# A change to a kernel

A Trainium2 kernel in raw Bass. Each change is traced through the code before it is run; then its result is given, and at the end why.

## The inputs

From the reference program:

~~~python
kernel_name = 'mk_adj_preln_d4_adj_r2_8f47ef'
~~~

The reference program's inputs, by name, type and shape:

~~~text
x: float32 [16, 512, 128]
adj: float32 [512, 512]
L0_gnn_W1: float32 [256, 128]
L0_gnn_b1: float32 [256]
L0_gnn_g1: float32 [256]
L0_gnn_be1: float32 [256]
L0_gnn_W2: float32 [128, 256]
L0_gnn_b2: float32 [128]
L0_gnn_g2: float32 [128]
L0_gnn_be2: float32 [128]
L1_gnn_Wg0: float32 [128, 128]
L1_gnn_bg0: float32 [128]
L1_gnn_Wg1: float32 [128, 128]
L1_gnn_bg1: float32 [128]
L1_gnn_Wih: float32 [4, 512, 128]
L1_gnn_Whh: float32 [4, 512, 128]
L1_gnn_bih: float32 [4, 512]
L1_gnn_bhh: float32 [4, 512]
L2_gnn_alpha_train: float32 [512]
L2_gnn_w: float32 [128, 128]
L2_gnn_d: float32 [128]
L2_gnn_fc_in_w: float32 [128, 128]
L2_gnn_fc_in_b: float32 [128]
L3_gnn_W1: float32 [128, 256]
L3_gnn_W2: float32 [256, 512]
L3_gnn_W3: float32 [512, 128]
~~~

## The kernel

This version passes the check below. Parts that the changes do not touch are left out, as marked.

~~~python
import numpy as np
def graph_stack_kernel(nc, d):
    import concourse.bass as bass
    from concourse import mybir
    from concourse.alu_op_type import AluOpType as ALU
    from contextlib import ExitStack, contextmanager
    from math import comb
# ... lines 8 to 20 stand in the diff
    DT = 1.0 / STEPS
    PAIRS = B // 2
    QUADS = B // 4
    I_, F_, G_, O_ = range(GATES)
    KB = 3
    KI = (STEPS + KB) // KB
    assert KB * KI == STEPS + 1
    rows = {}
    at = 0
    for name, n in (("bih", 4 * SKIPS), ("bhh", 4 * SKIPS), ("b1", C1), ("g1", C1), ("be1", C1), ("b2", 1),
                    ("g2", 1), ("be2", 1), ("bg1", 1), ("alpha", NT), ("d", 1), ("fcb", 1)):
# ... lines 32 to 37 stand in the diff
        nc.tensor.matmul(out, w[0], m[0], start=first, stop=False)
        nc.tensor.matmul(out, w[0], m[1], start=False, stop=False)
        return nc.tensor.matmul(out, w[1], m[0], start=False, stop=last)
    with ExitStack() as top:
        def sb(ctx, name, shape, dt=f32, side=None):
            return ctx.enter_context(nc.sbuf_tensor(name, shape, dt, side=side))
        def sb2(ctx, name, shape, side=None):
# ... lines 45 to 47 left out
        def sem(ctx, name):
            in_stage.append(nc.alloc_semaphore(name=name, num=windows[0][len(in_stage)]))
            return in_stage[-1]
# ... lines 51 to 57 left out
        bank = [top.enter_context(nc.psum_tensor(f"bank{i}", [P, 512], f32)) for i in range(8)]
        X = sb(top, "X", [P, B, NT, D])
        adj = sb(top, "adj", [P, NT, N])
        ident = sb(top, "ident", [P, P])
        ones = sb(top, "ones", [P, P])
        vec = sb(top, "vec", [P, NVEC])
        lstm_bias = sb(top, "lstm_bias", [P, 4 * SKIPS])
# ... lines 65 to 72 left out
        XN = [sb(top, f"XN{s}", [P, NT, D]) for s in range(2)]
        HN = [sb2(top, f"HN{s}", [P, NT, D]) for s in range(2)]
# ... lines 75 to 81 left out
        def wait_apart(eng, semaphore, value):
            eng.wait_ge(semaphore, value)
            for engine, passed in s_passed:
                if engine is eng:
                    eng.sem_inc(passed, 1)
# ... lines 87 to 97 left out
        def ln_stats(dve, ln, q, of=None):
# ... lines 99 to 123 left out
        def ln_apply(act, ln, s, q, of=None):
# ... lines 125 to 131 left out
        def ln_split(eng, ln, s, q, used=None, used_at=None):
            if used is not None:
                eng.wait_ge(used, used_at)
            wait_apart(eng, ln.xn_ready[s], q + 1)
            eng.tensor_copy(HN[s][0][:], XN[s][:]).then_inc(ln.hi_ready[s], 1)
            eng.wait_ge(ln.hi_ready[s], q + 1)
            eng.tensor_tensor(HN[s][1][:], XN[s][:], as_f32(HN[s][0][:]), ALU.subtract).then_inc(ln.ready[s], 1)
# ... lines 139 to 158 left out
        def ln_split_all(pool, ln, used, per=1):
# ... lines 160 to 171 left out
        def aggregate(out, h, matT):
            for m in range(NT):
# ... lines 174 to 189 stand in the diff
        Wg1 = sb2(l1, "Wg1", [P, D])
        l0 = l1.enter_context(ExitStack())
        W1T = sb2(l0, "W1T", [P, C1 * P])
        W2T = sb(l0, "W2T", [P, C1, D])
        H1 = sb(l0, "H1", [P, C1, B, N])
# ... lines 195 to 202 left out
        AhT = sb2(l0a, "AhT", [P, NT, N])
# ... lines 204 to 216 stand in the diff
            dstd = sb(c, "dstd", [P, NT])
            dinv2 = sb(c, "dinv2", [P, 2, NT])
            dinv = dinv2[:, 0]
            s_A = [sem(c, f"adj_rows_loaded_{t}") for t in range(NT)]
            s_x = [sem(c, f"x_loaded_{k}") for k in range(QUADS + 1)]
# ... lines 222 to 246 stand in the diff
            s_agg = sem(c, "l0_aggregated")
# ... lines 248 to 252 left out
            WARM = 24
# ... lines 254 to 281 stand in the diff
                nc.gpsimd.memset(ones[:], 1.0).then_inc(s_const, 1)
                nc.gpsimd.memset(eps_col[:], EPS).then_inc(s_const, 1)
# ... lines 284 to 304 stand in the diff
                with pool.Fori(0, PAIRS - 2) as q:
                    ln_split(pool, ln, 1, q + 1, s_agg, 2 * q + 2)
                    ln_split(pool, ln, 0, q + 2, s_agg, 2 * q + 3)
# ... lines 308 to 340 stand in the diff
                def pair(q, first, left):
                    for s in range(2):
                        b = 2 * q + s
                        pe.wait_ge(s_alo, b + 1)
                        for h in range(C1):
                            pe.wait_ge(s_h1, C1 * b + h + 1)
                            products(bank[2 + 2 * s + h][:], (W1T[0][:, h * P:(h + 1) * P], W1T[1][:, h * P:(h + 1) * P]),
# ... lines 348 to 389 stand in the diff
                def h1(q, s):
                    b = 2 * q + s
                    for h in range(C1):
                        wait_apart(act, s_w1, C1 * b + h + 1)
                        out = H1[:, h, bass.ds(b, 1)].rearrange("p a n -> p (a n)")
                        nc.scalar.activation(out, bank[2 + 2 * s + h][:], ACT.Identity, bias=col("b1", h)).then_inc(s_h1, 1)
                def pair(q, first, left):
# ... lines 397 to 406 left out
                    if left >= 3:
                        ln_std(act, ln, q + 3)
                act.sem_inc(s_h1, FREE)
                ln_std(act, ln, 1)
                ln_apply(act, ln, 0, 1)
                agg_hi(0, 0)
# ... lines 413 to 425 stand in the diff
                    nc.vector.scalar_tensor_tensor(out=deg[:, u:u + 1], in0=rowsum[:, u:u + 1], scalar=1.0, in1=bank[u][:, 0:1],
                                                   op0=ALU.add, op1=ALU.add).then_inc(s_deg, 1)
                dve.wait_ge(s_dstd, 1)
# ... lines 429 to 451 stand in the diff
                ln_rstd(dve, ln, 1)
                def agg_lo(q, s):
                    dve.wait_ge(s_ahi, 2 * q + s + 1)
                    nc.vector.tensor_tensor(AG[s][1][:], bank[s][:], as_f32(AG[s][0][:]), ALU.subtract).then_inc(s_alo, 1)
# ... lines 456 to 472 left out
                agg_lo(0, 0)
# ... lines 474 to 483 stand in the diff
                nc.vector.tensor_scalar(bias_g1[:], bank[6][:], col("bg1"), None, ALU.mult)
                dve.wait_ge(s_x[3], 16)
                dve.wait_ge(s_x[4], 16)
                all_pairs(dve, pair)
        l0a.close()
        with stage() as c:
            Y1 = [sb(c, f"Y1_{s}", [P, C1, N]) for s in range(4)]
            s_mv = sem(c, "bn1_mv_ready")
            s_std = sem(c, "bn1_std_ready")
            s_sc = sem(c, "bn1_scale_ready")
# ... lines 494 to 512 stand in the diff
                act.wait_ge(s_mv, 1)
                nc.scalar.activation(bn_std[:, 0:C1], bn[:, 0:C1, 1], ACT.Sqrt, bias=eps_col[:]).then_inc(s_std, 1)
                act.wait_ge(s_sc, 4)
                def bn1(b):
                    if b >= 4:
                        act.wait_ge(s_w2, b - 3)
# ... lines 519 to 531 stand in the diff
                    last = nc.vector.bn_aggr(bn[:, h], st1[:, h].rearrange("p b k -> p (b k)"))
                last.then_inc(s_mv, 1)
                dve.wait_ge(s_std, 1)
                nc.vector.reciprocal(bn_rstd[:, 0:C1], bn_std[:, 0:C1]).then_inc(s_sc, 1)
                dve.wait_ge(s_sc, 1)
                g, be = rows["g1"][0], rows["be1"][0]
                nc.vector.tensor_tensor(bn_scale[:, 0:C1], bn_rstd[:, 0:C1], vec[:, g:g + C1], ALU.mult).then_inc(s_sc, 1)
                dve.wait_ge(s_sc, 2)
                nc.vector.tensor_tensor(bn_shift[:, 0:C1], bn[:, 0:C1, 0], bn_scale[:, 0:C1], ALU.mult).then_inc(s_sc, 1)
                dve.wait_ge(s_sc, 3)
                nc.vector.tensor_tensor(bn_shift[:, 0:C1], vec[:, be:be + C1], bn_shift[:, 0:C1], ALU.subtract).then_inc(s_sc, 1)
                def out2(b):
                    dve.wait_ge(s_w2, b + 1)
# ... lines 545 to 567 stand in the diff
                    for h in range(C1):
# ... lines 569 to 576 stand in the diff
            s_std = sem(c, "bn2_std_ready")
            s_sc = sem(c, "bn2_scale_ready")
            s_y = sem(c, "bn2_applied")
            s_t = sem(c, "bn2_transposed")
            s_x = sem(c, "l0_x_added")
            ln = LN(c, "first_l1")
            block = c.enter_context(nc.Block())
            @block.scalar
            def _(act):
                act.wait_ge(s_mv, 1)
                nc.scalar.activation(bn_std[:, C1:C1 + 1], bn[:, C1, 1:2], ACT.Sqrt, bias=eps_col[:]).then_inc(s_std, 1)
                act.wait_ge(s_sc, 4)
                def normed(i):
                    for s in range(4):
                        b = 4 * i + s
                        wait_apart(act, s_t, b + 1)
                        nc.scalar.activation(Y2[s][:], H1[:, 0, bass.ds(b, 1)].rearrange("p a n -> p (a n)"), ACT.Identity,
                                             bias=bn_shift[:, C1:C1 + 1], scale=bn_scale[:, C1:C1 + 1]).then_inc(s_y, 1)
                with act.Fori(0, QUADS - 1) as i:
                    normed(i)
                ln_std(act, ln, 0)
                normed(QUADS - 1)
                ln_apply(act, ln, 0, 0)
                ln_apply(act, ln, 1, 0)
            @block.tensor
            def _(pe):
                pe.sem_inc(s_t, 4)
                with pe.Fori(0, QUADS) as i:
                    for s in range(4):
                        b = 4 * i + s
                        pe.wait_ge(s_y, b + 1)
                        pe.wait_ge(s_x, b + 1)
                        for t in range(NT):
                            last = nc.tensor.transpose(bank[s][:, t * P:(t + 1) * P], Y2[s][:, t * P:(t + 1) * P], ident[:])
                        last.then_inc(s_t, 1)
# ... lines 612 to 618 left out
                nc.vector.tensor_tensor(bn_scale[:, C1:C1 + 1], bn_rstd[:, C1:C1 + 1], col("g2"), ALU.mult).then_inc(s_sc, 1)
# ... lines 620 to 622 left out
                nc.vector.tensor_tensor(bn_shift[:, C1:C1 + 1], col("be2"), bn_shift[:, C1:C1 + 1], ALU.subtract).then_inc(s_sc, 1)
# ... lines 624 to 757 left out
            def _(pool):
                ln_split_all(pool, ln, s_a1)
                pool.wait_ge(s_alpha, 1)
                nc.gpsimd.tensor_scalar(alpha_half[:], alpha_half[:], 0.5 * DT, None, ALU.mult).then_inc(s_alpha, 1)
                pool.wait_ge(s_alpha, 2)
                nc.gpsimd.tensor_scalar(diag_col[:], alpha_half[:], -1.0, 1.0 - DT, ALU.mult, ALU.add).then_inc(s_alpha, 1)
                pool.wait_ge(s_alpha, 3)
                for t in range(NT):
                    nc.gpsimd.tensor_scalar(Pn[:, t], adj[:, t], alpha_half[:, t:t + 1], None, ALU.mult).then_inc(s_Pn, 1)
                    nc.gpsimd.tensor_scalar(Pdiag[:, t], ident[:], diag_col[:, t:t + 1], None, ALU.mult).then_inc(s_Pn, 1)
                for t in range(NT):
                    blk = Pn[:, t, t * P:(t + 1) * P]
                    pool.wait_ge(s_Pn, 2 * t + 2)
                    nc.gpsimd.tensor_tensor(blk, blk, Pdiag[:, t], ALU.add).then_inc(s_Pn, 1)
                for t in range(NT):
                    pool.wait_ge(s_Pn, 2 * NT + t + 1)
                    nc.gpsimd.tensor_copy(Pns[0][:, t], Pn[:, t]).then_inc(s_Pnhi, 1)
                for t in range(NT):
                    pool.wait_ge(s_Pnhi, t + 1)
                    nc.gpsimd.tensor_tensor(Pns[1][:, t], Pn[:, t], as_f32(Pns[0][:, t]), ALU.subtract)
# ... lines 778 to 876 left out
        def Q(i):
            return ident[:] if i == 0 else C[:, STEPS + 1 - i, 2]
# ... lines 879 to 881 left out
        def fill_bank(i):
# ... lines 883 to 895 stand in the diff
# ... lines 896 to 899 left out
            gate_g = [sb(c, f"lstm_gate_g_{s}", [P, N]) for s in range(2)]
# ... lines 901 to 906 left out
            s_x = [sem(c, f"lstm_x_split_{s}") for s in range(2)]
# ... lines 908 to 915 left out
            block = c.enter_context(nc.Block())
# ... lines 917 to 923 left out
            def _(pool):
                def split_x(w, i, t, s):
                    n = w.done(i, t)
                    hi, lo = (w.view(part) for part in slot(w, i, t, s))
# ... lines 928 to 970 left out
            def _(pe):
# ... lines 972 to 975 left out
                def chain_step(i):
# ... lines 977 to 981 left out
                    if i == 0:
                        last = nc.tensor.matmul(out[:, 2 * D:3 * D], wTd[:], wT[:], start=True, stop=True)
                    elif i < STEPS:
                        last = nc.tensor.matmul(out[:, 2 * D:3 * D], Q(i), Q(1), start=True, stop=True)
                    last.then_inc(s_chain, 1)
                def beside_p1(k):
# ... lines 988 to 999 stand in the diff
                def turn(w, i):
                    for n, (t, s) in enumerate(w.steps):
                        last_order = w.before.order(-1) if i == 0 and t == 0 and w.before else w.order(t - 1)
                        x = slot(w, i, t, s)
                        pe.wait_ge(s_x[s], w.done(i, t) + 1)
# ... lines 1005 to 1059 left out
            def _(dve):
# ... lines 1061 to 1100 left out
                def split_PT(u):
# ... lines 1102 to 1104 left out
                    nc.vector.tensor_tensor(PT[1][:, u], bank[1 + 4 * (u % 2)][:], as_f32(PT[0][:, u]), ALU.subtract).then_inc(s_PTlo, 1)
# ... lines 1106 to 1109 left out
                def beside_p1(k):
# ... lines 1111 to 1120 stand in the diff
                        nc.vector.tensor_reduce(p1[:], Pn[:], AX.X, ALU.add).then_inc(s_p1, 1)
                    elif k == 6 + STEPS:
# ... lines 1123 to 1126 left out
                nc.vector.tensor_scalar(fcb_all[:], ones[:], col("fcb"), None, ALU.mult)
# ... lines 1128 to 1136 left out
        def placed(name, shape, at, dt=f32r):
# ... lines 1138 to 1141 left out
        WqT = (WqT_hi, WqT_lo)
        W_raw, W_split, at = [], [], P2T_at
        for name, shape in (("W1s", [P, H3A * P]), ("W2s", [P, H3A, H3B * P]), ("W3s", [P, H3B, D])):
            hi, at = placed(name + "_hi", shape, at)
            W_raw.append(placed(name + "_raw", shape, at, f32)[0])
            lo, at = placed(name + "_lo", shape, at)
# ... lines 1148 to 1154 left out
        with stage() as c:
# ... lines 1156 to 1171 left out
            s_adj = sem(c, "adj_loaded_again")
# ... lines 1173 to 1179 stand in the diff
            s_yhi = sem(c, "l2_y_hi_ready")
            s_ylo = sem(c, "l2_y_lo_ready")
            s_w = sem(c, "l2_w_done")
# ... lines 1183 to 1192 left out
            block = c.enter_context(nc.Block())
# ... lines 1194 to 1196 left out
            def power(n):
# ... lines 1198 to 1208 stand in the diff
            def _(pe):
                def h_turn(b):
                    pe.wait_ge(s_hx, b - H_EARLY + 1)
                    for t in range(NT):
                        last = nc.tensor.transpose(h_bank(b)[:, t * P:(t + 1) * P], H[:, b, t * P:(t + 1) * P], ident[:])
# ... lines 1214 to 1256 left out
                def quad(g, more):
# ... lines 1258 to 1261 left out
                    w(2 * g + 1, 0)
# ... lines 1263 to 1275 stand in the diff
                            pe.wait_ge(s_t1, NT * g + t - 1)
                        apply_cube(t, Z).then_inc(s_r1, 1)
                    if more:
                        y(2 * g + 2, 1)
                    else:
                        pe.wait_ge(ln.ready[0], PAIRS + 2)
                        pe.wait_ge(s_Tlo, NT)
# ... lines 1283 to 1303 left out
            def _(act):
# ... lines 1305 to 1313 left out
                def quad(g, more):
# ... lines 1315 to 1325 left out
                    if more:
                        ln_std(act, ln, q + 3)
# ... lines 1328 to 1336 stand in the diff
                        act.wait_ge(s_w3, 48)
                        for raw, (hi, lo) in zip(W_raw, W_split):
                            nc.scalar.activation(hi[:], raw[:], ACT.Copy).then_inc(s_w3hi, 1)
                    if more:
# ... lines 1341 to 1360 left out
            def _(pool):
                def residual(g, j):
                    pool.wait_ge(s_we, 2 + NT * (4 * g + j) + NT)
                    nc.gpsimd.tensor_tensor(WF[:, 0, j].rearrange("p t f -> p (t f)"), WF[:, 0, j].rearrange("p t f -> p (t f)"),
                                            X[:, bass.ds(4 * g + j, 1)].rearrange("p a t f -> p (a t f)"), ALU.add).then_inc(s_wx, 1)
                def quad(g, more):
                    for h in range(2):
                        q = 2 * g + h
# ... lines 1369 to 1374 stand in the diff
                ln_split(pool, ln, 1, 0)
                ln_split(pool, ln, 0, 1, s_y, KB)
                pool.wait_ge(s_adj, 16)
                for t in range(NT):
# ... lines 1379 to 1384 stand in the diff
                    nc.gpsimd.tensor_tensor(lo[:], raw[:], as_f32(hi[:]), ALU.subtract)
            @block.vector
            def _(dve):
                def y_lo(q, s):
                    for k in range(KB):
                        dve.wait_ge(s_yhi, KB * (2 * q + s) + k + 1)
# ... lines 1391 to 1400 left out
                def quad(g, more):
# ... lines 1402 to 1418 left out
                    for t in range(NT):
# ... lines 1420 to 1428 stand in the diff
                        y_lo(2 * g + 2, 1)
                    dve.wait_ge(s_wx, 4 * g + 4)
                    for t in range(NT):
                        dve.wait_ge(s_r2, NT * g + t + 1)
                        nc.vector.tensor_tensor(X[:, bass.ds(4 * g, 4), t], bank[6 + t % 2][:].rearrange("p (b f) -> p b f", b=4),
                                                WF[:, 0, :, t], ALU.add).then_inc(s_xo, 1)
# ... lines 1435 to 1496 left out
        with stage() as c:
# ... lines 1498 to 1674 left out
            def _(pool):
                ln_split_all(pool, ln, s_u1)
# ... lines 1677 to 1740 left out
            @block.sync
            def _(sp):
# ... lines 1743 to 1762 stand in the diff
~~~

## The check

Each version is built for the chip and then run in the instruction-level simulator with its race detector on. The run must end, and the outputs must be finite and agree with the reference within bounds. A version can fail by a data race, a semaphore race, a deadlock, NaN or inf, wrong values, a read of memory that it has not written, or a refusal by the build. The simulator fills memory that was never written with NaN and refuses most reads of bytes that still belong to an earlier tile.

## Change 1, to the kernel above

~~~diff
--- before.py
+++ after.py
@@ -8,13 +8,12 @@
     ACT = mybir.ActivationFunctionType
     AX = mybir.AxisListType
     f32, f32r = mybir.dt.float32, mybir.dt.float32r
-    B, N, D = d["x"].shape
-    P = 128
-    NT = N // P
-    C1 = d["L0_gnn_W1"].shape[0] // P
-    H3A = d["L3_gnn_W1"].shape[1] // P
-    H3B = d["L3_gnn_W2"].shape[1] // P
-    SKIPS = d["L1_gnn_Wih"].shape[0]
+    P, B, NT, D = d["x"].shape
+    N = NT * P
+    C1 = d["L0_W1T"].shape[1] // P
+    H3A = d["L3_W1"].shape[1] // P
+    H3B = d["L3_W2"].shape[2] // P
+    SKIPS = d["L1_WihT"].shape[1]
     GATES = 4
     EPS = 1e-5
     STEPS = 8
@@ -32,6 +31,7 @@
         rows[name] = (at, n)
         at += n
     NVEC = at
+    assert d["vectors"].shape == (P, NVEC)
     def as_f32(ap):
         return ap.bitcast(f32)
     def products(out, w, m, first, last):
@@ -174,16 +174,18 @@
                 last = products(out, (h[0][:, m], h[1][:, m]), (matT[0][:, m], matT[1][:, m]), m == 0, m == NT - 1)
             return last
         lstm = top.enter_context(ExitStack())
-        w_n = sb(lstm, "w_n", [P, D])
+        wT = sb(lstm, "wT", [P, D])
         fc_n = sb(lstm, "fc_n", [P, D])
         WihT_at = nc.sbuf_base
         WihT = sb2(lstm, "WihT", [P, SKIPS, GATES * D])
         WhhT = sb2(lstm, "WhhT", [P, SKIPS - 1, GATES * D])
-        wih_raw = nc.alloc_sbuf_tensor_at("Wih_raw", [P, SKIPS, GATES, P], f32, offset=WihT_at + 4 * SKIPS * GATES * D)
-        whh_raw = nc.alloc_sbuf_tensor_at("Whh_raw", [P, SKIPS - 1, GATES, P], f32,
+        wih_raw = nc.alloc_sbuf_tensor_at("Wih_raw", [P, SKIPS, GATES * D], f32, offset=WihT_at + 4 * SKIPS * GATES * D)
+        whh_raw = nc.alloc_sbuf_tensor_at("Whh_raw", [P, SKIPS - 1, GATES * D], f32,
                                           offset=WihT_at + 4 * (3 * SKIPS - 1) * GATES * D)
         l1 = lstm.enter_context(ExitStack())
+        AT_at = nc.sbuf_base
         AT = sb2(l1, "AT", [P, NT, N])
+        AT_raw = nc.alloc_sbuf_tensor_at("AT_raw", [P, NT, N], f32, offset=AT_at + 4 * NT * N)
         bias_g0 = sb(l1, "bias_g0", [P, NT, D])
         bias_g1 = sb(l1, "bias_g1", [P, N])
         Wg0 = sb(l1, "Wg0_hi_lo", [P, 2, D], f32r)
@@ -204,13 +206,10 @@
         with stage() as c:
             AG = [sb2(c, f"AG{s}", [P, N]) for s in range(2)]
             As = H1[:, 0, 0:NT]
-            vrows = sb(c, "vrows", [NVEC, P])
+            w1n = sb(c, "w1n", [P, C1 * P])
+            wgn = sb(c, "wgn", [P, 2, D])
             bg0_row = sb(c, "bg0_row", [1, D])
-            w1n = sb(c, "w1n", [P, C1, D])
-            w2n = sb(c, "w2n", [P, C1 * P])
-            wgn = sb(c, "wgn", [P, 2, D])
             A_offdiag = sb(c, "A_offdiag", [P, NT, P])
-            diag_add = sb(c, "diag_add", [P, P])
             rowsum = sb(c, "rowsum", [P, NT])
             rowsum_diag = sb(c, "rowsum_diag", [P, NT, P])
             deg = sb(c, "deg", [P, NT])
@@ -222,25 +221,22 @@
             s_vec = sem(c, "vectors_loaded")
             s_w1n = sem(c, "W1_loaded")
             s_w = sem(c, "small_weights_loaded")
-            s_lw = sem(c, "lstm_and_diffusion_weights_loaded")
+            s_lw = sem(c, "later_matrices_loaded")
             s_const = sem(c, "constants_set")
             s_off = sem(c, "diagonal_removed")
             s_row = sem(c, "row_sums_ready")
+            s_loop = sem(c, "self_loops_added")
             s_col = sem(c, "column_sums_ready")
             s_deg = sem(c, "degree_ready")
             s_dstd = sem(c, "degree_root_ready")
             s_dinv = sem(c, "degree_inverse_root_ready")
             s_rows = sem(c, "rows_scaled")
-            s_diag = sem(c, "scaled_diagonal_added")
             s_AhT = sem(c, "scaled_adj_transposed")
             s_Ahhi = sem(c, "AhT_hi_ready")
             s_Ahlo = sem(c, "AhT_lo_ready")
-            s_tr = sem(c, "weights_transposed")
-            s_whi = sem(c, "weight_hi_ready")
-            s_wlo = sem(c, "weight_lo_ready")
-            s_vecT = sem(c, "vectors_transposed")
-            s_vecs = sem(c, "vector_columns_ready")
-            s_wg = sem(c, "gcn_weights_hi_ready")
+            s_whi = sem(c, "weights_hi_ready")
+            s_wlo = sem(c, "W1_lo_ready")
+            s_half = sem(c, "first_batch_half_hi_ready")
             s_rd = sem(c, "row_sum_diagonals_ready")
             s_bc = sem(c, "broadcasts_ready")
             ln = LN(c, "l0", by=dinv2)
@@ -254,28 +250,24 @@
             block = c.enter_context(nc.Block())
             @block.sync
             def _(sp):
+                def load_x(k, b, n):
+                    sp.dma_start(X[:, b:b + n], d["x"][:, b:b + n]).then_inc(s_x[k], 16)
                 for t in range(NT):
-                    sp.dma_start(adj[:, t], d["adj"][t * P:(t + 1) * P, :]).then_inc(s_A[t], 16)
-                def load_x(k, b, n):
-                    sp.dma_start(X[:, b:b + n], d["x"][b:b + n].rearrange("b (t p) f -> p b t f", p=P)).then_inc(s_x[k], 16)
+                    sp.dma_start(As[:, t], d["adj"][:, t]).then_inc(s_A[t], 16)
                 load_x(0, 0, 2)
-                srcs = {"bih": d["L1_gnn_bih"], "bhh": d["L1_gnn_bhh"]}
-                for name in ("bih", "bhh"):
-                    a, n = rows[name]
-                    sp.dma_start(vrows[a:a + n, :], srcs[name].rearrange("l (g p) -> (l g) p", p=P)).then_inc(s_vec, 16)
-                for name, key in (("b1", "L0_gnn_b1"), ("g1", "L0_gnn_g1"), ("be1", "L0_gnn_be1"), ("b2", "L0_gnn_b2"),
-                                  ("g2", "L0_gnn_g2"), ("be2", "L0_gnn_be2"), ("bg1", "L1_gnn_bg1"),
-                                  ("alpha", "L2_gnn_alpha_train"), ("d", "L2_gnn_d"), ("fcb", "L2_gnn_fc_in_b")):
-                    a, n = rows[name]
-                    sp.dma_start(vrows[a:a + n, :], d[key].rearrange("(r p) -> r p", p=P)).then_inc(s_vec, 16)
                 load_x(1, 2, 2)
+                sp.dma_start(W2T[:], d["L0_W2T"]).then_inc(s_w, 16)
+                sp.dma_start(wgn[:], d["L1_Wg"]).then_inc(s_w, 16)
+                sp.dma_start(bg0_row[:], d["L1_bg0"]).then_inc(s_w, 16)
                 for q in range(1, QUADS):
                     load_x(1 + q, 4 * q, 4)
-                sp.dma_start(wih_raw[:], d["L1_gnn_Wih"].rearrange("l (g p) k -> p l g k", p=P)).then_inc(s_lw, 16)
-                sp.dma_start(whh_raw[:], d["L1_gnn_Whh"][1:SKIPS].rearrange("l (g p) k -> p l g k", p=P)).then_inc(s_lw, 16)
-                sp.dma_start(w_n[:], d["L2_gnn_w"]).then_inc(s_lw, 16)
-                sp.dma_start(fc_n[:], d["L2_gnn_fc_in_w"]).then_inc(s_lw, 16)
-                sp.wait_ge(s_lw, 64)
+                sp.dma_start(AT_raw[:], d["adjT"]).then_inc(s_lw, 16)
+                sp.dma_start(wih_raw[:], d["L1_WihT"]).then_inc(s_lw, 16)
+                sp.dma_start(whh_raw[:], d["L1_WhhT"][:, 1:SKIPS]).then_inc(s_lw, 16)
+                sp.dma_start(adj[:], d["adj"]).then_inc(s_lw, 16)
+                sp.dma_start(wT[:], d["L2_wT"]).then_inc(s_lw, 16)
+                sp.dma_start(fc_n[:], d["L2_fc"]).then_inc(s_lw, 16)
+                sp.wait_ge(s_lw, 96)
             @block.gpsimd
             def _(pool):
                 nc.gpsimd.memset(ident[:], 0.0).then_inc(s_const, 1)
@@ -284,21 +276,29 @@
                 pool.wait_ge(s_const, 3)
                 nc.gpsimd.affine_select(out=ident[:], in_=ident[:], compare_op=ALU.not_equal, fill=1.0, base=0,
                                         pattern=[[-1, P]], channel_multiplier=1).then_inc(s_const, 1)
+                def diagonal_block(t):
+                    return As[:, t, t * P:(t + 1) * P]
+                def self_loops(t):
+                    pool.wait_ge(s_off, t + 1)
+                    pool.wait_ge(s_row, t + 1)
+                    nc.gpsimd.tensor_tensor(diagonal_block(t), diagonal_block(t), ident[:], ALU.add).then_inc(s_loop, 1)
                 for t in range(NT):
                     pool.wait_ge(s_A[t], 16)
-                    nc.gpsimd.affine_select(out=A_offdiag[:, t], in_=adj[:, t, t * P:(t + 1) * P], compare_op=ALU.not_equal, fill=0.0,
+                    nc.gpsimd.affine_select(out=A_offdiag[:, t], in_=diagonal_block(t), compare_op=ALU.not_equal, fill=0.0,
                                             base=0, pattern=[[-1, P]], channel_multiplier=1).then_inc(s_off, 1)
-                t = NT - 1
-                pool.wait_ge(s_dinv, 2)
-                nc.gpsimd.tensor_scalar(diag_add[:], ident[:], dinv[:, t:t + 1], None, ALU.mult).then_inc(s_rd, 1)
-                nc.gpsimd.tensor_scalar(As[:, t], adj[:, t], dinv[:, t:t + 1], None, ALU.mult).then_inc(s_rd, 1)
-                pool.wait_ge(s_rd, 2)
-                blk = As[:, t, t * P:(t + 1) * P]
-                nc.gpsimd.tensor_tensor(blk, blk, diag_add[:], ALU.add).then_inc(s_diag, 1)
-                ln_split(nc.gpsimd, ln, 0, 0)
+                    if t > 0:
+                        self_loops(t - 1)
+                self_loops(NT - 1)
+                pool.wait_ge(s_whi, 1)
+                nc.gpsimd.tensor_tensor(W1T[1][:], w1n[:], as_f32(W1T[0][:]), ALU.subtract).then_inc(s_wlo, 1)
+                half = slice(0, NT // 2)
+                wait_apart(pool, ln.xn_ready[0], 1)
+                nc.gpsimd.tensor_copy(HN[0][0][:, half], XN[0][:, half]).then_inc(s_half, 1)
+                pool.wait_ge(s_half, 1)
+                nc.gpsimd.tensor_tensor(HN[0][1][:, half], XN[0][:, half], as_f32(HN[0][0][:, half]), ALU.subtract).then_inc(s_half, 1)
                 for t in range(NT):
                     nc.gpsimd.tensor_scalar(rowsum_diag[:, t], ident[:], rowsum[:, t:t + 1], None, ALU.mult).then_inc(s_rd, 1)
-                pool.wait_ge(s_wg, 2)
+                pool.wait_ge(s_whi, 3)
                 nc.gpsimd.tensor_tensor(Wg0[:, 1], wgn[:, 0], as_f32(Wg0[:, 0]), ALU.subtract)
                 nc.gpsimd.tensor_tensor(Wg1[1][:], wgn[:, 1], as_f32(Wg1[0][:]), ALU.subtract)
                 ln_split(pool, ln, 0, 1, s_agg, 1)
@@ -308,33 +308,27 @@
                 ln_split(pool, ln, 1, PAIRS - 1, s_agg, 2 * PAIRS - 2)
             @block.tensor
             def _(pe):
+                def keep_running(n):
+                    for _ in range(n):
+                        nc.tensor.transpose(bank[7][:, 0:P], ident[:], ident[:])
                 pe.wait_ge(s_const, 4)
-                for n in range(WARM):
-                    nc.tensor.transpose(bank[7][:, 0:P], ident[:], ident[:])
+                keep_running(WARM)
                 for t in range(NT):
                     pe.wait_ge(s_A[t], 16)
                     pe.wait_ge(s_off, t + 1)
                     for u in range(NT):
-                        rows_t = A_offdiag[:, t] if u == t else adj[:, t, u * P:(u + 1) * P]
+                        rows_t = A_offdiag[:, t] if u == t else As[:, t, u * P:(u + 1) * P]
                         last = nc.tensor.matmul(bank[u][:, 0:1], rows_t, ones[:, 0:1], start=(t == 0), stop=(t == NT - 1))
                         if t == NT - 1:
                             last.then_inc(s_col, 1)
-                pe.wait_ge(s_w1n, 16)
-                for i in range(C1):
-                    last = nc.tensor.transpose(bank[4][:, i * P:(i + 1) * P], w1n[:, i], ident[:])
-                last.then_inc(s_tr, 1)
+                keep_running(8)
                 pe.wait_ge(s_deg, NT)
-                pe.wait_ge(s_diag, NT)
+                pe.wait_ge(s_rows, NT)
                 for u in range(NT):
                     for t in range(NT):
                         last = nc.tensor.transpose(bank[u][:, t * P:(t + 1) * P], As[:, t, u * P:(u + 1) * P], ident[:])
                     last.then_inc(s_AhT, 1)
-                pe.wait_ge(s_w, 64)
-                for i in range(C1):
-                    last = nc.tensor.transpose(bank[5][:, i * P:(i + 1) * P], w2n[:, i * P:(i + 1) * P], ident[:])
-                last.then_inc(s_tr, 1)
-                pe.wait_ge(s_vec, 16 * 12)
-                nc.tensor.transpose(bank[6][:, 0:NVEC], vrows[:], ident[0:NVEC, 0:NVEC]).then_inc(s_vecT, 1)
+                keep_running(12)
                 def agg(q, s):
                     pe.wait_ge(ln.ready[s], q + 2)
                     aggregate(bank[s][:], HN[s], AhT).then_inc(s_agg, 1)
@@ -348,42 +342,48 @@
                                      (AG[s][0][:], AG[s][1][:]), True, True).then_inc(s_w1, 1)
                         if left:
                             agg(q + 1, s)
+                pe.wait_ge(s_half, 2)
                 pe.wait_ge(ln.ready[0], 2)
-                pe.wait_ge(s_Ahlo, NT)
-                agg(0, 0)
+                for m in range(NT):
+                    pe.wait_ge(s_Ahlo, m + 1)
+                    last = products(bank[0][:], (HN[0][0][:, m], HN[0][1][:, m]), (AhT[0][:, m], AhT[1][:, m]), m == 0, m == NT - 1)
+                last.then_inc(s_agg, 1)
                 agg(0, 1)
-                pe.wait_ge(s_rd, 2 + NT)
+                pe.wait_ge(s_rd, NT)
+                pe.wait_ge(s_w, 48)
                 nc.tensor.matmul(bank[7][:, 0:D], ones[0:1, :], bg0_row[:], start=True, stop=True)
-                pe.wait_ge(s_vecs, 1)
                 for t in range(NT):
                     last = nc.tensor.matmul(bank[6][:, t * P:(t + 1) * P], ones[:], rowsum_diag[:, t], start=True, stop=True)
                 last.then_inc(s_bc, 1)
-                pe.wait_ge(s_wlo, 2)
+                pe.wait_ge(s_wlo, 1)
                 all_pairs(pe, pair)
             @block.scalar
             def _(act):
-                act.dma_start(w1n[:], d["L0_gnn_W1"].rearrange("(c p) k -> p c k", p=P)).then_inc(s_w1n, 16)
-                act.dma_start(w2n[:], d["L0_gnn_W2"]).then_inc(s_w, 16)
-                act.dma_start(wgn[:, 0], d["L1_gnn_Wg0"]).then_inc(s_w, 16)
-                act.dma_start(wgn[:, 1], d["L1_gnn_Wg1"]).then_inc(s_w, 16)
-                act.dma_start(bg0_row[:], d["L1_gnn_bg0"].rearrange("(a n) -> a n", a=1)).then_inc(s_w, 16)
+                act.dma_start(w1n[:], d["L0_W1T"]).then_inc(s_w1n, 16)
+                act.dma_start(vec[:], d["vectors"]).then_inc(s_vec, 16)
                 act.wait_ge(s_const, 4)
                 nc.scalar.activation(bn_std[:, 0:1], eps_col[:], ACT.Sqrt)
+                act.wait_ge(s_w1n, 16)
+                nc.scalar.activation(W1T[0][:], w1n[:], ACT.Copy).then_inc(s_whi, 1)
                 act.wait_ge(s_deg, NT)
                 nc.scalar.activation(dstd[:], deg[:], ACT.Sqrt).then_inc(s_dstd, 1)
-                act.wait_ge(s_tr, 1)
-                nc.scalar.activation(W1T[0][:], bank[4][:, 0:C1 * P], ACT.Copy).then_inc(s_whi, 1)
-                for u in range(NT):
+                act.wait_ge(s_dinv, 1)
+                for t in range(2, NT):
+                    act.wait_ge(s_loop, t + 1)
+                    nc.scalar.activation(As[:, t], As[:, t], ACT.Identity, scale=dinv[:, t:t + 1]).then_inc(s_rows, 1)
+                def AhT_hi(u):
                     act.wait_ge(s_AhT, u + 1)
                     nc.scalar.activation(AhT[0][:, u], bank[u][:], ACT.Copy).then_inc(s_Ahhi, 1)
+                AhT_hi(0)
                 ln_std(act, ln, 0)
+                AhT_hi(1)
+                AhT_hi(2)
+                AhT_hi(3)
                 ln_apply(act, ln, 0, 0)
                 ln_apply(act, ln, 1, 0)
-                act.wait_ge(s_tr, 2)
-                nc.scalar.activation(W2T[:].rearrange("p c d -> p (c d)"), bank[5][:, 0:C1 * P], ACT.Copy).then_inc(s_whi, 1)
-                act.wait_ge(s_w, 64)
-                nc.scalar.activation(Wg0[:, 0], wgn[:, 0], ACT.Copy).then_inc(s_wg, 1)
-                nc.scalar.activation(Wg1[0][:], wgn[:, 1], ACT.Copy).then_inc(s_wg, 1)
+                act.wait_ge(s_w, 48)
+                nc.scalar.activation(Wg0[:, 0], wgn[:, 0], ACT.Copy).then_inc(s_whi, 1)
+                nc.scalar.activation(Wg1[0][:], wgn[:, 1], ACT.Copy).then_inc(s_whi, 1)
                 def agg_hi(q, s):
                     act.wait_ge(s_agg, 2 * q + s + 1)
                     nc.scalar.activation(AG[s][0][:], bank[s][:], ACT.Copy).then_inc(s_ahi, 1)
@@ -413,13 +413,13 @@
                 ln_apply(act, ln, 1, 1)
                 agg_hi(0, 1)
                 ln_std(act, ln, 2)
-                act.wait_ge(s_vecs, 1)
+                act.wait_ge(s_vec, 16)
                 all_pairs(act, pair)
             @block.vector
             def _(dve):
                 for t in range(NT):
                     dve.wait_ge(s_A[t], 16)
-                    nc.vector.tensor_reduce(rowsum[:, t:t + 1], adj[:, t], AX.X, ALU.add).then_inc(s_row, 1)
+                    nc.vector.tensor_reduce(rowsum[:, t:t + 1], As[:, t], AX.X, ALU.add).then_inc(s_row, 1)
                 dve.wait_ge(s_row, NT)
                 for u in range(NT):
                     dve.wait_ge(s_col, u + 1)
@@ -429,23 +429,20 @@
                 for s in range(2):
                     nc.vector.reciprocal(dinv2[:, s], dstd[:]).then_inc(s_dinv, 1)
                 dve.wait_ge(s_dinv, 2)
-                for t in range(NT - 1):
-                    nc.vector.tensor_scalar(As[:, t], adj[:, t], dinv[:, t:t + 1], None, ALU.mult).then_inc(s_rows, 1)
-                for t in range(NT - 1):
-                    dve.wait_ge(s_rows, t + 1)
-                    blk = As[:, t, t * P:(t + 1) * P]
-                    nc.vector.scalar_tensor_tensor(out=blk, in0=ident[:], scalar=dinv[:, t:t + 1], in1=blk,
-                                                   op0=ALU.mult, op1=ALU.add).then_inc(s_diag, 1)
+                for t in range(2):
+                    dve.wait_ge(s_loop, t + 1)
+                    nc.vector.tensor_scalar(As[:, t], As[:, t], dinv[:, t:t + 1], None, ALU.mult).then_inc(s_rows, 1)
                 dve.wait_ge(s_x[0], 16)
                 ln_first_stats(dve, ln)
-                dve.wait_ge(s_whi, 1)
-                nc.vector.tensor_tensor(W1T[1][:], bank[4][:, 0:C1 * P], as_f32(W1T[0][:]), ALU.subtract).then_inc(s_wlo, 1)
                 ln_rstd(dve, ln, 0)
                 for u in range(NT):
                     dve.wait_ge(s_Ahhi, u + 1)
                     nc.vector.tensor_tensor(AhT[1][:, u], bank[u][:], as_f32(AhT[0][:, u]), ALU.subtract).then_inc(s_Ahlo, 1)
-                dve.wait_ge(s_vecT, 1)
-                nc.vector.tensor_copy(vec[:], bank[6][:, 0:NVEC]).then_inc(s_vecs, 1)
+                half = slice(NT // 2, NT)
+                dve.wait_ge(ln.xn_ready[0], 1)
+                nc.vector.tensor_copy(HN[0][0][:, half], XN[0][:, half]).then_inc(ln.hi_ready[0], 1)
+                dve.wait_ge(ln.hi_ready[0], 1)
+                nc.vector.tensor_tensor(HN[0][1][:, half], XN[0][:, half], as_f32(HN[0][0][:, half]), ALU.subtract).then_inc(ln.ready[0], 1)
                 ln_split(nc.vector, ln, 1, 0)
                 dve.wait_ge(s_x[1], 16)
                 ln_stats(dve, ln, 1)
@@ -474,10 +471,9 @@
                 dve.wait_ge(s_x[2], 16)
                 ln_stats(dve, ln, 2)
                 agg_lo(0, 1)
-                dve.wait_ge(s_whi, 2)
-                dve.wait_ge(s_vecs, 1)
+                dve.wait_ge(s_vec, 16)
                 a, b = rows["bih"][0], rows["bhh"][0]
-                nc.vector.tensor_tensor(lstm_bias[:], vec[:, a:a + 4 * SKIPS], vec[:, b:b + 4 * SKIPS], ALU.add).then_inc(s_wlo, 1)
+                nc.vector.tensor_tensor(lstm_bias[:], vec[:, a:a + 4 * SKIPS], vec[:, b:b + 4 * SKIPS], ALU.add)
                 dve.wait_ge(s_bc, 1)
                 for t in range(NT):
                     nc.vector.tensor_scalar(bias_g0[:, t], bank[7][:, 0:D], rowsum[:, t:t + 1], None, ALU.mult)
@@ -494,19 +490,10 @@
             s_y = sem(c, "bn1_applied")
             s_w2 = sem(c, "w2_done")
             s_o = sem(c, "out2_ready")
-            s_jt = sem(c, "matrix_transposed")
             s_jhi = sem(c, "matrix_hi_ready")
-            s_jlo = sem(c, "matrix_lo_ready")
-            JOBS = 2 * SKIPS - 1 + NT
-            def job_bank(k):
-                return bank[4 + k % 4]
-            def job(k):
-                if k < SKIPS:
-                    return [wih_raw[:, k, g] for g in range(GATES)], WihT[0][:, k], WihT[1][:, k]
-                if k < 2 * SKIPS - 1:
-                    return [whh_raw[:, k - SKIPS, g] for g in range(GATES)], WhhT[0][:, k - SKIPS], WhhT[1][:, k - SKIPS]
-                u = k - (2 * SKIPS - 1)
-                return [adj[:, t, u * P:(u + 1) * P] for t in range(NT)], AT[0][:, u], AT[1][:, u]
+            jobs = [(AT_raw[:, u], AT[0][:, u], AT[1][:, u]) for u in range(NT)]
+            jobs += [(wih_raw[:, k], WihT[0][:, k], WihT[1][:, k]) for k in range(SKIPS)]
+            jobs += [(whh_raw[:, k], WhhT[0][:, k], WhhT[1][:, k]) for k in range(SKIPS - 1)]
             block = c.enter_context(nc.Block())
             @block.scalar
             def _(act):
@@ -519,13 +506,14 @@
                     for h in range(C1):
                         nc.scalar.activation(Y1[b % 4][:, h], H1[:, h, b], ACT.Relu,
                                              bias=bn_shift[:, h:h + 1], scale=bn_scale[:, h:h + 1]).then_inc(s_y, 1)
-                def job_hi(k):
-                    act.wait_ge(s_jt, k + 1)
-                    nc.scalar.activation(job(k)[1], job_bank(k)[:], ACT.Copy).then_inc(s_jhi, 1)
                 for b in range(B):
                     bn1(b)
-                    if 2 <= b < 2 + JOBS:
-                        job_hi(b - 2)
+            @block.gpsimd
+            def _(pool):
+                for k, (raw, hi, lo) in enumerate(jobs):
+                    nc.gpsimd.tensor_copy(hi, raw).then_inc(s_jhi, 1)
+                    pool.wait_ge(s_jhi, k + 1)
+                    nc.gpsimd.tensor_tensor(lo, raw, as_f32(hi), ALU.subtract)
             @block.vector
             def _(dve):
                 for h in range(C1):
@@ -545,23 +533,10 @@
                     nc.vector.tensor_scalar(H1[:, 0, b], bank[b % 4][:], col("b2"), None, ALU.add).then_inc(s_o, 1)
                     dve.wait_ge(s_o, b + 1)
                     nc.vector.bn_stats(st2[:, b], H1[:, 0, b])
-                def job_lo(k):
-                    dve.wait_ge(s_jhi, k + 1)
-                    nc.vector.tensor_tensor(job(k)[2], job_bank(k)[:], as_f32(job(k)[1]), ALU.subtract).then_inc(s_jlo, 1)
                 for b in range(B):
-                    if 1 <= b < 1 + JOBS:
-                        job_lo(b - 1)
                     out2(b)
             @block.tensor
             def _(pe):
-                def transposes(k):
-                    if k >= 4:
-                        pe.wait_ge(s_jlo, k - 3)
-                    for i, tile in enumerate(job(k)[0]):
-                        last = nc.tensor.transpose(job_bank(k)[:, i * P:(i + 1) * P], tile, ident[:])
-                    last.then_inc(s_jt, 1)
-                for k in range(4):
-                    transposes(k)
                 for b in range(B):
                     if b >= 4:
                         pe.wait_ge(s_o, b - 3)
@@ -569,8 +544,6 @@
                         pe.wait_ge(s_y, C1 * b + h + 1)
                         last = nc.tensor.matmul(bank[b % 4][:], W2T[:, h], Y1[b % 4][:, h], start=(h == 0), stop=(h == C1 - 1))
                     last.then_inc(s_w2, 1)
-                    if 2 <= b < JOBS - 2:
-                        transposes(b + 2)
         with stage() as c:
             Y2 = [sb(c, f"Y2_{s}", [P, N]) for s in range(4)]
             s_mv = sem(c, "bn2_mv_ready")
@@ -883,13 +856,11 @@
             return bank[5 if i % 2 == 0 else 1]
         with stage() as c:
             d_col = sb(c, "d_col", [P, 1])
-            wT = sb(c, "wT", [P, D])
             wTd = sb(c, "wTd", [P, D])
             fcb_all = sb(c, "fcb_all", [P, P])
             s_PT = sem(c, "P_transposed")
             s_PThi = sem(c, "PT_hi_ready")
             s_PTlo = sem(c, "PT_lo_ready")
-            s_wt = sem(c, "l2_w_transposed")
             s_wts = sem(c, "l2_w_columns_ready")
             s_chain = sem(c, "Q_step_multiplied")
             s_Q = sem(c, "Q_step_copied")
@@ -988,12 +959,9 @@
                     if k < 2:
                         pe.wait_ge(s_PTlo, k + 1)
                         transpose_P(2 + k)
-                    elif k == 2:
-                        pe.wait_ge(s_PTlo, 3)
-                        nc.tensor.transpose(bank[1][:, 0:D], w_n[:], ident[:]).then_inc(s_wt, 1)
                     elif k == 4:
                         pe.wait_ge(s_PTlo, NT)
-                        pe.wait_ge(s_wts, 3)
+                        pe.wait_ge(s_wts, 2)
                         chain_step(0)
                     elif 5 <= k <= 4 + STEPS:
                         chain_step(k - 4)
@@ -1111,10 +1079,8 @@
                     if k < 2:
                         split_PT(2 + k)
                     elif k == 3:
-                        dve.wait_ge(s_wt, 1)
                         dve.wait_ge(s_wts, 1)
-                        nc.vector.tensor_copy(wT[:], bank[1][:, 0:D]).then_inc(s_wts, 1)
-                        nc.vector.tensor_scalar(wTd[:], bank[1][:, 0:D], d_col[:], DT, ALU.mult, ALU.mult).then_inc(s_wts, 1)
+                        nc.vector.tensor_scalar(wTd[:], wT[:], d_col[:], DT, ALU.mult, ALU.mult).then_inc(s_wts, 1)
                     elif 4 <= k <= 4 + STEPS:
                         chain_copy(k - 4)
                     elif k == 5 + STEPS:
@@ -1173,7 +1139,6 @@
             s_w3 = sem(c, "l3_weights_loaded")
             s_w3hi = sem(c, "l3_weights_hi_ready")
             s_sq = sem(c, "l3_adj_squared")
-            s_T = sem(c, "l3_matrix_transposed")
             s_Thi = sem(c, "l3_matrix_hi_ready")
             s_Tlo = sem(c, "l3_matrix_lo_ready")
             s_y = sem(c, "l2_y_done")
@@ -1198,11 +1163,11 @@
                 return (P2T, n) if n < NT else (P3T, n - NT)
             @block.sync
             def _(sp):
-                sp.dma_start(adj[:], d["adj"].rearrange("(t p) n -> p t n", p=P)).then_inc(s_adj, 16)
+                sp.dma_start(adj[:], d["adjT"]).then_inc(s_adj, 16)
                 sp.wait_ge(s_y, KB * B)
-                sp.dma_start(W_raw[0][:], d["L3_gnn_W1"]).then_inc(s_w3, 16)
-                sp.dma_start(W_raw[1][:], d["L3_gnn_W2"].rearrange("(t p) n -> p t n", p=P)).then_inc(s_w3, 16)
-                sp.dma_start(W_raw[2][:], d["L3_gnn_W3"].rearrange("(t p) n -> p t n", p=P)).then_inc(s_w3, 16)
+                sp.dma_start(W_raw[0][:], d["L3_W1"]).then_inc(s_w3, 16)
+                sp.dma_start(W_raw[1][:], d["L3_W2"]).then_inc(s_w3, 16)
+                sp.dma_start(W_raw[2][:], d["L3_W3"]).then_inc(s_w3, 16)
                 sp.wait_ge(s_adj, 16)
                 sp.wait_ge(s_w3, 48)
             @block.tensor
@@ -1263,13 +1228,6 @@
                     w(2 * g + 1, 1)
                     if more:
                         y(2 * g + 2, 0)
-                    else:
-                        pe.wait_ge(s_sq, NT)
-                        pe.wait_ge(s_ylo, KB * B)
-                        for u in range(NT):
-                            for t in range(NT):
-                                last = nc.tensor.transpose(bank[u][:, t * P:(t + 1) * P], adj[:, t, u * P:(u + 1) * P], ident[:])
-                            last.then_inc(s_T, 1)
                     pe.wait_ge(s_z, 4 * g + 4)
                     for t in range(NT):
                         if t >= 2:
@@ -1328,9 +1286,6 @@
                         y_hi(q + 2, 0)
                         ln_apply(act, ln, 0, q + 3)
                     for t in range(NT):
-                        if not more:
-                            act.wait_ge(s_T, t + 1)
-                            nc.scalar.activation(WqT[0][:, t], bank[t][:], ACT.Copy).then_inc(s_Thi, 1)
                         act.wait_ge(s_t1, NT * g + t + 1)
                         nc.scalar.activation(Z1[0][:, :, t], WF[:, 1, :, t], ACT.Copy).then_inc(s_z1hi, 1)
                     if not more:
@@ -1369,6 +1324,12 @@
                         ln_split(pool, ln, 1, q + 1, s_y, KB * (2 * q + 2))
                         if h == 0 or more:
                             ln_split(pool, ln, 0, q + 2, s_y, KB * (2 * q + 3))
+                        else:
+                            pool.wait_ge(s_y, KB * B)
+                            for t in range(NT):
+                                nc.gpsimd.tensor_copy(WqT[0][:, t], adj[:, t]).then_inc(s_Thi, 1)
+                                pool.wait_ge(s_Thi, t + 1)
+                                nc.gpsimd.tensor_tensor(WqT[1][:, t], adj[:, t], as_f32(WqT[0][:, t]), ALU.subtract).then_inc(s_Tlo, 1)
                         residual(g, 2 * h)
                         residual(g, 2 * h + 1)
                 ln_split(pool, ln, 0, 0)
@@ -1379,6 +1340,7 @@
                     nc.gpsimd.tensor_tensor(adj[:, t], adj[:, t], adj[:, t], ALU.mult).then_inc(s_sq, 1)
                 with pool.Fori(0, QUADS - 1) as g:
                     quad(g, True)
+                pool.wait_ge(s_sq, NT)
                 quad(QUADS - 1, False)
                 for k, (raw, (hi, lo)) in enumerate(zip(W_raw, W_split)):
                     pool.wait_ge(s_w3hi, k + 1)
@@ -1420,9 +1382,6 @@
                         dve.wait_ge(s_r1, NT * g + t + 1)
                         nc.vector.tensor_tensor(WF[:, 1, :, t], bank[6 + t % 2][:].rearrange("p (b f) -> p b f", b=4), WF[:, 1, :, t],
                                                 ALU.add).then_inc(s_t1, 1)
-                        if not more:
-                            dve.wait_ge(s_Thi, t + 1)
-                            nc.vector.tensor_tensor(WqT[1][:, t], bank[t][:], as_f32(WqT[0][:, t]), ALU.subtract).then_inc(s_Tlo, 1)
                         dve.wait_ge(s_z1hi, NT * g + t + 1)
                         nc.vector.tensor_tensor(Z1[1][:, :, t], WF[:, 1, :, t], as_f32(Z1[0][:, :, t]), ALU.subtract).then_inc(s_z1, 1)
                     if more:
@@ -1743,20 +1702,45 @@
                 with sp.Fori(0, QUADS) as g:
                     for t in range(NT):
                         sp.wait_ge(s_fo, 1 + NT * g + t + 1)
-                        sp.dma_start(d["out"][bass.ds(4 * g, 4), t * P:(t + 1) * P, :].rearrange("b p f -> p b f"),
-                                     X[:, bass.ds(4 * g, 4), t]).then_inc(s_out, 16)
+                        sp.dma_start(d["out"][:, t, bass.ds(4 * g, 4)], X[:, bass.ds(4 * g, 4), t]).then_inc(s_out, 16)
                 sp.wait_ge(s_out, 16 * NT * QUADS)
+def laid_out(v):
+    P = 128
+    def tiles(a):
+        return a.reshape(-1, P, a.shape[1]).transpose(1, 0, 2)
+    B, N, D = v["x"].shape
+    vectors = [v[name].reshape(-1, P) for name in (
+        "L1_gnn_bih", "L1_gnn_bhh", "L0_gnn_b1", "L0_gnn_g1", "L0_gnn_be1", "L0_gnn_b2", "L0_gnn_g2", "L0_gnn_be2",
+        "L1_gnn_bg1", "L2_gnn_alpha_train", "L2_gnn_d", "L2_gnn_fc_in_b")]
+    return {
+        "x": v["x"].reshape(B, N // P, P, D).transpose(2, 0, 1, 3),
+        "adj": tiles(v["adj"]),
+        "adjT": tiles(v["adj"].T),
+        "vectors": np.concatenate(vectors).T,
+        "L0_W1T": v["L0_gnn_W1"].T,
+        "L0_W2T": tiles(v["L0_gnn_W2"].T),
+        "L1_Wg": np.stack([v["L1_gnn_Wg0"], v["L1_gnn_Wg1"]], axis=1),
+        "L1_bg0": v["L1_gnn_bg0"].reshape(1, -1),
+        "L1_WihT": v["L1_gnn_Wih"].transpose(2, 0, 1),
+        "L1_WhhT": v["L1_gnn_Whh"].transpose(2, 0, 1),
+        "L2_wT": v["L2_gnn_w"].T,
+        "L2_fc": v["L2_gnn_fc_in_w"],
+        "L3_W1": v["L3_gnn_W1"],
+        "L3_W2": tiles(v["L3_gnn_W2"]),
+        "L3_W3": tiles(v["L3_gnn_W3"]),
+    }
 def kernel(**inputs):
     import concourse.bacc as bacc
     from concourse import mybir
     from concourse.bass_utils import run_bass_kernel_spmd
     nc = bacc.Bacc("TRN2", target_bir_lowering=False, num_devices=1)
+    B, N, D = inputs["x"].shape
     arrays, aps = {}, {}
-    for name, a in inputs.items():
+    for name, a in laid_out({name: np.asarray(a) for name, a in inputs.items()}).items():
         a = np.ascontiguousarray(a)
         arrays[name + "_dram"] = a
         aps[name] = nc.dram_tensor(name + "_dram", a.shape, mybir.dt.from_np(a.dtype), kind="ExternalInput").ap()
-    aps["out"] = nc.dram_tensor("out_dram", inputs["x"].shape, mybir.dt.float32, kind="ExternalOutput").ap()
+    aps["out"] = nc.dram_tensor("out_dram", (128, N // 128, B, D), mybir.dt.float32, kind="ExternalOutput").ap()
     graph_stack_kernel(nc, aps)
     r = run_bass_kernel_spmd(nc, [arrays], core_ids=[0])
-    return r.results[0]["out_dram"]
+    return np.ascontiguousarray(r.results[0]["out_dram"].transpose(2, 1, 0, 3).reshape(B, N, D))
~~~

### Trace

1. Hunks, in order.
- Header: P, B, NT, D and the C1, H3A, H3B, SKIPS counts come from relaid arrays; an assert on `vectors` is added.
- Weights: `w_n` becomes `wT`; `wih_raw` and `whh_raw` are reshaped; `AT_raw` is placed at `AT_at + 4*NT*N`.
- Stage l0 buffers and semaphores: `vrows`, `w2n`, `diag_add` go; `s_loop`, `s_half` come; `s_tr`, `s_vecT`, `s_vecs`, `s_wg`, `s_diag` go.
- Sync: loads `As`, X, `W2T`, `wgn`, `bg0_row`, `AT_raw`, the LSTM raws, `adj`, `wT`, `fc_n`.
- GpSimd: self loops, W1T low part, first half of `HN[0]`.
- PE: warming in bank 7, column sums from `As`, no weight transposes, hand-written first aggregation.
- ACT and DVE: W1T high part, `As` rows split 2 and 2, AhT, second half of `HN[0]`.
- bn1 stage: GpSimd splits 11-style jobs (`NT + 2*SKIPS - 1`) from raws; PE transposes go.
- L2: `wTd` from `wT`, `s_wts` 3 to 2. L2/L3 tail: `adjT` load, GpSimd builds `WqT`.
- Output and host: new layouts, `laid_out`.

2. Are the layouts right? x becomes `reshape(B, NT, P, D).transpose(2,0,1,3)`, so X[p,b,t,f] is unchanged. `tiles(adj.T)[:,u]` holds row u*P+p of the transpose, the same as the old four transposes into AT tile u. `tiles(W2.T)[:,h]` is [k, D], as `W2T[:, h]` was. `vectors` joins names in the order of `rows`. `L1_WihT` is [D, SKIPS, 4D], so shape[1] is SKIPS. `L3_W2` is [P, H3A, H3B*P], so shape[2]//P is H3B. The output is inverted by `transpose(2,1,0,3)`. All values agree.

3. Do the raw tensors overlap safely? `AT_raw` starts after the high half of AT, on the low half, as `wih_raw` does for WihT. A job copies `hi` from `raw`, waits `s_jhi >= k+1`, then writes `lo` over the same bytes of `raw` element for element, in one instruction. The first, middle and last job touch disjoint slices. The loads finished at `sp.wait_ge(s_lw, 96)`: six DMAs of 16.

4. `As` in place, for t=0: GpSimd reads the diagonal block after `s_A[0]`, then adds `ident` after `s_off >= 1` and `s_row >= 1`, so DVE's row sum has read it. In the column sums PE reads `A_offdiag` when u == t, never that block of `As`. Scaling whole rows must follow PE's column sums: `s_dinv` comes after `s_deg`, which comes after `s_col`. ACT takes t=2,3 after `s_dinv >= 1`, and the s=0 reciprocal, which is `dinv`, is issued first on DVE's strict FIFO. DVE takes t=0,1. `s_rows` reaches 2+2=4 and only the full count is awaited. H1 overwrites `As` only after the transposes, which ACT awaited through `s_AhT`.

5. Banks: transposes into bank u wait `s_deg >= 4`. ACT reads bank u after `s_AhT`, DVE after `s_Ahhi`. The first aggregation writes bank 0 after `s_Ahlo >= 1`, when DVE has finished bank 0; bank 1 follows `s_Ahlo >= 4`. Bank 7 warming is PE only. The Trainium skill's PSUM page says any two engines in one bank and quadrant together collide; these waits keep them apart.

6. Is there a cycle at the start? DVE reaches `ln_rstd(0)` and needs ACT's `ln_std`, which is behind `AhT_hi(0)`, which needs all four `s_rows`. DVE issued its two before. ACT then does AhT 1 to 3 and `ln_apply`. No cycle shows.

7. Weights: GpSimd reads `w1n` after `s_whi >= 1`, behind ACT's `s_w1n` wait. It reads `wgn` after `s_whi >= 3`, behind `s_w >= 48` (three DMAs). PE awaits `s_wlo >= 1`, `s_rd >= 4`, `s_w >= 48`. `vec` is awaited by ACT and DVE. These hold.

8. The split of `HN[0]` at q=0. Before, one engine did both operations and the last ended in `.then_inc(ln.ready[s], 1)`. Now GpSimd reads `XN[0][:, half]` for tiles 0,1 twice and raises only `s_half` to 2. DVE reads tiles 2,3 and alone raises `ln.ready[0]`. PE waits `s_half >= 2` and `ln.ready[0] >= 2`, so the reads of `HN[0]` are covered. Its next writer, `ln_split(pool, ln, 0, 1, s_agg, 1)`, waits on that aggregation. HN is closed.

9. Who overwrites `XN[0]` next, and does that writer know GpSimd has finished? `ln_apply(act, ln, 0, 1)` on ACT produces the data of pair 1 in `XN[0]`; XN has only two slots. Its body is left out, so the routes to ACT are listed. `s_half` is awaited by PE alone. PE's signal after that wait is `s_agg`, but ACT awaits it first in `agg_hi(0, 0)`, after `ln_apply(act, ln, 0, 1)`. GpSimd's `s_wlo` precedes the half split. `s_rd` goes to PE after both aggregations. Its next `ready[0]` comes from the q=1 split, which itself needs `xn_ready[0] >= 2`.

10. Could DVE carry the order? Between its half and `ln_rstd(dve, ln, 1)` it runs `ln_split(nc.vector, ln, 1, 0)`, a wait on `s_x[1]` and `ln_stats(dve, ln, 1)`. Its `agg_lo(0, 0)` comes after. No printed wait there looks at `s_half`. PE's `ready >= q+2` implies `ready` starts at 1, which fits a writer waiting `ready[s] >= q+1`; for q=1 that is 2, met by DVE's increment alone. `wait_apart` raises its mark right after the wait, before the GpSimd reads finish, so a mark would not help either. ACT's write of tiles 0,1 is unordered with GpSimd's subtract reading them.

11. Remaining places. `wTd`: `s_wts` reaches 2 and PE waits 2; `wT` arrived by `s_lw`. `WqT`: GpSimd waits `s_y >= KB*B`, already needed by the split just before it (`KB*(2q+2)` with q=PAIRS-1), and `s_sq >= NT` was met. Nothing printed for the last y products waits on the later `residual` calls, so no cycle shows. PE still awaits `s_Tlo >= NT`. The memory under `WqT` is set in left-out lines.

12. Weighing: layouts, banks, `As` and the in-place raws hold. The one open access is `XN[0]` tiles 0,1: GpSimd's read at q=0 against ACT's write at q=1, missing on every schedule even where the timing is kind. A semaphore complaint on `xn_ready[0]`, from the same missing order, is the second possibility. The forecast is a data race.

Verdict before the run: it fails with a data race (chance of passing: 14 in 100).

### Result

The version failed with a data race.

~~~text
RaceCondition: Single-core race (core 0)
WRITE(XN0) without proper synchronization with prior op READ(XN0) which is Pool instruction #20, but this WRITE is only synchronized with Pool instructions through #17.
Prior Instruction I-109 :  PL TensorTensor wait:S[first_batch_half_hi_ready]>=1 out=[dt.float32r@HN0_lo_set:[[512, 128], [1, 256]]] in=[dt.float32@XN0_set:[[512, 128], [1, 256]], dt.float32@HN0_hi_set:[[512, 128], [1, 256]]] op=AluOpType.subtract  update:S[first_batch_half_hi_ready]++1
Current Instruction I-557 : ACT Activation out=[dt.float32@XN0_set:[[512, 128], [1, 128]]] in=[dt.float32@X_set+1024:[[8192, 128], [1, 128]], dt.float32@shift_set:[[8, 128], [1, 1]], dt.float32@rstd_set:[[8, 128], [1, 1]], 0] func=ActivationFunctionType.Relu 
~~~

## Trying a fix

Steps 9 and 10 found it: Pool #20 (I-109) reads `XN0`, ACT's I-557 overwrites it from `ln_apply(act, ln, 0, 1)`, and ACT knows Pool only through #17. The repair must make ACT await `first_batch_half_hi_ready` at 2 before that call.

~~~diff
--- before.py
+++ after.py
@@ -409,4 +409,5 @@
                 act.sem_inc(s_h1, FREE)
                 ln_std(act, ln, 1)
+                act.wait_ge(s_half, 2)
                 ln_apply(act, ln, 0, 1)
                 agg_hi(0, 0)
~~~

`s_half` reaches 2 only when the subtract has finished reading `XN[0]`, and that needs no more than ACT's earlier `ln_apply(act, ln, 0, 0)`, so the wait closes the race without a cycle. It also orders the second raise of `ln.xn_ready[0]` after GpSimd's wait. Nothing raises `s_half` past 2. The main risk is a later fault that this one hid, likely around the memory under `WqT`. Chance of passing: 77 in 100.

The patched version passed the check.

The run confirms that the missing wait was the reported fault, and that no second one shows; the patched version was not run on a chip. The wait cures the fault, giving up only the overlap of pair 1's `ln_apply` with GpSimd's half split. The `WqT` worry guessed at left-out lines.

## Why change 1 failed

The rule is that a buffer's next writer must be ordered after every engine that still reads it. It comes from the race message and from the Trainium skill's architecture page, by which engines run in parallel and only semaphores order them. Before the change, GpSimd ran `ln_split(nc.gpsimd, ln, 0, 0)` whole, and its last operation raised `ln.ready[0]`. A chip has the same missing order and could feed wrong low parts to the first aggregation; not run.

The trace in hindsight. The forecast was right, by the right cause. Step 9 decided it, with step 10 excluding DVE as a carrier. Step 9 has false words: "`s_half` is awaited by PE alone"; GpSimd also has `pool.wait_ge(s_half, 1)`, though ACT still has no wait. The result settles the doubt left by the unprinted body of `ln_apply`: nothing there covers the subtract. The start value of `ready` in step 10 was inferred from `q + 2`, since the LN setup is left out. Step 12's second possibility, a semaphore complaint on `xn_ready[0]`, was not reported, and the patched version shows none with only the new wait added. The `WqT` memory doubt in step 11 is settled for the simulator by that same pass.

To carry over. When one engine's work on a shared buffer is split between two, and only one keeps raising the old semaphore, check that the buffer's next writer, as well as the consumer of the result, is ordered after both, by its own wait or through another engine's.
